# Rescheduling the layer-norm/KV/Q front phase: finer Q-projection groups, batched KV matmuls per stage, and reordered start-up loads

A Trainium2 kernel in raw Bass for eight cores, reviewed for correctness before it was run.

## The reference

~~~python
import numpy as np
import jax
import jax.numpy as jnp
def _softmax(x, axis=-1):
    return jax.nn.softmax(x, axis=axis)
def _gelu(x):
    return jax.nn.gelu(x, approximate=True)
def _silu(x):
    return jax.nn.silu(x)
def _sigmoid(x):
    return jax.nn.sigmoid(x)
def _layernorm(x, axis=-1, eps=1e-5):
    m = jnp.mean(x, axis=axis, keepdims=True)
    v = jnp.var(x, axis=axis, keepdims=True)
    return (x - m) / jnp.sqrt(v + eps)
def _scatter_add(tgt, idx, src, axis=0):
    return tgt.at[idx].add(src)
def _segment_sum(src, seg, n):
    return jax.ops.segment_sum(src, seg, n)
kernel_name = 'mk_sandwich_d1_jaxref_4096_aedf91'
def setup_inputs(seed: int = 0):
    np.random.seed(seed)
    _w = jnp.asarray
    def _L0_attn_setup():
        import jax, jax.numpy as jnp
        import numpy as np
        H = 32
        DH = 128
        WINDOW = 512
        SCALE = 1.0 / float(np.sqrt(DH))
        ROPE_BASE = 10000.0
        def _rope_cache(S, D, base=ROPE_BASE):
            inv_freq = 1.0 / base ** (np.arange(0, D, 2, dtype=np.float32) / D)
            t = np.arange(S, dtype=np.float32)
            f = np.outer(t, inv_freq)
            cos = np.zeros((S, D), dtype=np.float32)
            sin = np.zeros((S, D), dtype=np.float32)
            cos[:, 0::2] = np.cos(f)
            cos[:, 1::2] = np.cos(f)
            sin[:, 0::2] = np.sin(f)
            sin[:, 1::2] = np.sin(f)
            return (jnp.asarray(cos), jnp.asarray(sin))
        def _rotate_half(x):
            h = x.shape[-1] // 2
            return jnp.concatenate([-x[..., h:], x[..., :h]], axis=-1)
        def _sliding_window_attn(Q, K, V, scale, window):
            B, Hh, S, D = Q.shape
            out = jnp.zeros_like(Q)
            half = window // 2
            for i in range(0, S, half):
                end = min(i + window, S)
                Qw = Q[:, :, i:end]
                Kw = K[:, i:end]
                Vw = V[:, i:end]
                scores = jnp.einsum('bhqd,bkd->bhqk', Qw, Kw) * scale
                attn = jax.nn.sigmoid(scores)
                attn = attn / jnp.sum(attn, axis=-1, keepdims=True)
                wout = jnp.einsum('bhqk,bkd->bhqd', attn, Vw)
                if i == 0:
                    out = out.at[:, :, i:end].set(wout)
                else:
                    oe = min(i + half, S)
                    alpha = jnp.linspace(0.0, 1.0, oe - i, dtype=Q.dtype).reshape(1, 1, -1, 1)
                    blended = (1.0 - alpha) * out[:, :, i:oe] + alpha * wout[:, :, :oe - i]
                    out = out.at[:, :, i:oe].set(blended)
                    if oe < end:
                        out = out.at[:, :, oe:end].set(wout[:, :, oe - i:])
            return out
        key = jax.random.key(seed)
        k0, k1, k2, k3, k4 = jax.random.split(key, 5)
        B, S, HD = (8, 1024, 4096)
        x = jax.random.normal(k0, (B, S, HD), dtype=jnp.float32)
        Wq = jax.random.normal(k1, (HD, HD), dtype=jnp.float32) * 0.02
        Wk = jax.random.normal(k2, (DH, HD), dtype=jnp.float32) * 0.02
        Wv = jax.random.normal(k3, (DH, HD), dtype=jnp.float32) * 0.02
        Wo = jax.random.normal(k4, (HD, HD), dtype=jnp.float32) * 0.02
        return {'x': x, 'Wq': Wq, 'Wk': Wk, 'Wv': Wv, 'Wo': Wo}
    _L0_attn_in = _L0_attn_setup()
    def _L0_ffn_setup():
        import jax, jax.numpy as jnp
        import numpy as np
        R = 16
        ALPHA = 32
        SCALING = ALPHA / R
        E = 8
        TOP_K = 2
        key = jax.random.key(seed)
        ks = jax.random.split(key, 5)
        B, S, D = (4, 2048, 4096)
        x = jax.random.normal(ks[0], (B, S, D), dtype=jnp.float32)
        base_W = jax.random.normal(ks[1], (D, D), dtype=jnp.float32) * 0.02
        router_W = jax.random.normal(ks[2], (E, D), dtype=jnp.float32) * 0.02
        lora_A = jax.random.normal(ks[3], (E, D, R), dtype=jnp.float32) * 0.02
        lora_B = jax.random.normal(ks[4], (E, R, D), dtype=jnp.float32) * 0.02
        return {'x': x, 'base_W': base_W, 'router_W': router_W, 'lora_A': lora_A, 'lora_B': lora_B}
    _L0_ffn_in = _L0_ffn_setup()
    _d = {
        "L0_attn_x": _L0_attn_in["x"],
        "L0_attn_Wq": _L0_attn_in["Wq"],
        "L0_attn_Wk": _L0_attn_in["Wk"],
        "L0_attn_Wv": _L0_attn_in["Wv"],
        "L0_attn_Wo": _L0_attn_in["Wo"],
        "L0_ffn_base_W": _L0_ffn_in["base_W"],
        "L0_ffn_router_W": _L0_ffn_in["router_W"],
        "L0_ffn_lora_A": _L0_ffn_in["lora_A"],
        "L0_ffn_lora_B": _L0_ffn_in["lora_B"],
    }
    _x0 = _d["L0_attn_x"]
    _d["L0_attn_x"] = jax.random.normal(jax.random.fold_in(jax.random.key(seed), 1), (2, 4096, 4096), dtype=_x0.dtype)
    del _x0
    return _d
def reference(L0_attn_x, L0_attn_Wq, L0_attn_Wk, L0_attn_Wv, L0_attn_Wo, L0_ffn_base_W, L0_ffn_router_W, L0_ffn_lora_A, L0_ffn_lora_B):
    def _L0_attn_ref(x, Wq, Wk, Wv, Wo):
        import jax, jax.numpy as jnp
        import numpy as np
        H = 32
        DH = 128
        WINDOW = 512
        SCALE = 1.0 / float(np.sqrt(DH))
        ROPE_BASE = 10000.0
        def _rope_cache(S, D, base=ROPE_BASE):
            inv_freq = 1.0 / base ** (np.arange(0, D, 2, dtype=np.float32) / D)
            t = np.arange(S, dtype=np.float32)
            f = np.outer(t, inv_freq)
            cos = np.zeros((S, D), dtype=np.float32)
            sin = np.zeros((S, D), dtype=np.float32)
            cos[:, 0::2] = np.cos(f)
            cos[:, 1::2] = np.cos(f)
            sin[:, 0::2] = np.sin(f)
            sin[:, 1::2] = np.sin(f)
            return (jnp.asarray(cos), jnp.asarray(sin))
        def _rotate_half(x):
            h = x.shape[-1] // 2
            return jnp.concatenate([-x[..., h:], x[..., :h]], axis=-1)
        def _sliding_window_attn(Q, K, V, scale, window):
            B, Hh, S, D = Q.shape
            out = jnp.zeros_like(Q)
            half = window // 2
            for i in range(0, S, half):
                end = min(i + window, S)
                Qw = Q[:, :, i:end]
                Kw = K[:, i:end]
                Vw = V[:, i:end]
                scores = jnp.einsum('bhqd,bkd->bhqk', Qw, Kw) * scale
                attn = jax.nn.sigmoid(scores)
                attn = attn / jnp.sum(attn, axis=-1, keepdims=True)
                wout = jnp.einsum('bhqk,bkd->bhqd', attn, Vw)
                if i == 0:
                    out = out.at[:, :, i:end].set(wout)
                else:
                    oe = min(i + half, S)
                    alpha = jnp.linspace(0.0, 1.0, oe - i, dtype=Q.dtype).reshape(1, 1, -1, 1)
                    blended = (1.0 - alpha) * out[:, :, i:oe] + alpha * wout[:, :, :oe - i]
                    out = out.at[:, :, i:oe].set(blended)
                    if oe < end:
                        out = out.at[:, :, oe:end].set(wout[:, :, oe - i:])
            return out
        B, S, HD = x.shape
        Q = (x @ Wq.T).reshape(B, S, H, DH).transpose(0, 2, 1, 3)
        K = x @ Wk.T
        V = x @ Wv.T
        cos, sin = _rope_cache(S, DH)
        Qr = Q * cos + _rotate_half(Q) * sin
        Kr = K * cos + _rotate_half(K) * sin
        out = _sliding_window_attn(Qr, Kr, V, SCALE, WINDOW)
        out = out.transpose(0, 2, 1, 3).reshape(B, S, HD)
        return out @ Wo.T
    def _L0_ffn_ref(x, base_W, router_W, lora_A, lora_B):
        import jax, jax.numpy as jnp
        import numpy as np
        R = 16
        ALPHA = 32
        SCALING = ALPHA / R
        E = 8
        TOP_K = 2
        base = jnp.einsum('bsd,od->bso', x, base_W)
        logits = jnp.einsum('bsd,ed->bse', x, router_W)
        probs = jax.nn.softmax(logits.astype(jnp.float32), axis=-1)
        top_vals, top_idx = jax.lax.top_k(probs, TOP_K)
        rw = top_vals / jnp.sum(top_vals, axis=-1, keepdims=True)
        w_dense = jnp.sum(jax.nn.one_hot(top_idx, E, dtype=rw.dtype) * rw[..., None], axis=-2).astype(x.dtype)
        mid = jnp.einsum('bsd,edr->bser', x, lora_A)
        mid = mid * w_dense[..., None]
        inc = jnp.einsum('bser,erd->bsd', mid, lora_B)
        return base + inc * SCALING
    x = L0_attn_x
    x = x + _layernorm(_L0_attn_ref(_layernorm(x, axis=-1), L0_attn_Wq, L0_attn_Wk, L0_attn_Wv, L0_attn_Wo), axis=-1)
    x = x + _layernorm(_L0_ffn_ref(_layernorm(x, axis=-1), L0_ffn_base_W, L0_ffn_router_W, L0_ffn_lora_A, L0_ffn_lora_B), axis=-1)
    return x
~~~

## The kernel before

This version passed the check below.

Parts that the change does not touch are left out, as marked.

~~~python
import contextlib
import numpy as np
import concourse.bass as bass
import concourse.mybir as mybir
from concourse.bass_utils import run_bass_kernel_spmd
F32 = mybir.dt.float32
BF16 = mybir.dt.bfloat16
AF = mybir.ActivationFunctionType
ALU = mybir.AluOpType
AX = mybir.AxisListType
D = 4096
DH = 128
H = 32
TOWN = 1024
TEXT = 1536
NT = 8
NTX = 12
EPS = 1e-5
SCALE = 1.0 / float(np.sqrt(DH))
NCORES = 8
WO_SLABS = [(512 * i, 512) for i in range(7)] + [(3584, 256), (3840, 256)]
BASE_SLABS = [(512 * i, 512) for i in range(6)] + [(3584, 256), (3072, 512), (3840, 256)]
def _rope_cache(S=4096, Dh=DH, base=10000.0):
# ... lines 24 to 29 left out
    sin[:, 0::2] = np.sin(f); sin[:, 1::2] = np.sin(f)
    return cos, sin
class Sem:
    __slots__ = ("h", "n", "name")
# ... lines 34 to 37 left out
ENGINES = ("sync", "gpsimd", "tensor", "vector", "scalar")
class Prog:
# ... lines 40 to 42 left out
    def sem(self, name):
        return Sem(self.nc.alloc_semaphore(name=name), name)
    def op(self, eng, fn, waits=(), inc=None, inc_by=1):
        if inc is not None:
            inc.n += inc_by
        self.ops[eng].append((fn, tuple(waits), inc, inc_by))
    def emit(self):
        block = self.nc.Block()
        with block:
            for eng_name in ENGINES:
                oplist = self.ops[eng_name]
                def make(oplist):
                    def body(eng):
                        for fn, waits, inc, inc_by in oplist:
                            for s, v in waits:
                                if v > 0:
                                    eng.wait_ge(s.h, v)
                            inst = fn(eng)
                            if inc is not None:
                                inst.then_inc(inc.h, inc_by)
                    return body
                getattr(block, eng_name)(make(oplist))
def tok(s):
    return (s, s.n)
def build_program():
    nc = bass.Bass("TRN2", target_bir_lowering=False)
    def din(name, shape, dt=F32):
        return nc.dram_tensor(name, list(shape), dt, kind="ExternalInput").ap()
# ... lines 71 to 78 left out
    kcs = din("kcs", (TEXT, 2 * DH))
    vmask = din("vmask", (128, NTX))
    alpha_in = din("alpha_in", (128, 16))
    identity = din("identity", (128, 128))
    out_hbm = nc.dram_tensor("out", [TOWN, D], F32, kind="ExternalOutput").ap()
    x1_dram = nc.dram_tensor("x1_scratch", [TOWN, D], BF16, kind="Internal").ap()
    BASE = 16384 + 64
    CONST = BASE
    R2 = BASE + 2560
    R1 = R2 + 65536
    W = R1 + 65536
    SCR = W + 65536
    def sb(name, shape, dt, off):
        return nc.alloc_sbuf_tensor_at(name, list(shape), dt, offset=off)
    identB = sb("identB", (128, 128), BF16, CONST)
    alpha_s = sb("alpha_s", (128, 16), F32, CONST + 256)
    vmask_s = sb("vmask_s", (128, NTX), F32, CONST + 320)
    urs = sb("urs", (128, 32), F32, CONST + 384)
    st = sb("st", (128, NT, 8, 6), F32, CONST + 704)
# ... lines 98 to 120 left out
    krT = sb("krT", (128, TEXT), BF16, SCR)
    v_aug = sb("v_aug", (128, NTX, 130), BF16, SCR + 3072)
    ct1 = [sb(f"ct1_{i}", (128, 128), F32, SCR + 6208 + 512 * i) for i in range(4)]
    ct2 = [sb(f"ct2_{i}", (128, 128), F32, SCR + 8256 + 512 * i) for i in range(4)]
    cbl = [sb(f"cbl_{i}", (128, 128), BF16, SCR + 10304 + 256 * i) for i in range(4)]
    QR_OFF = [W + 16384, W + 18432, W + 30720, SCR + 11328]
# ... lines 127 to 132 left out
    SLOT_OFF = [W + 49152, W + 57344, W, W + 8192, W + 16384, W + 24576, W + 32768, W + 40960]
# ... lines 134 to 144 left out
    ps_all = es.enter_context(nc.psum_tensor("ps_all", [128, 4096], F32))
    ps = [ps_all[:, 512 * i:512 * (i + 1)] for i in range(8)]
    P = Prog(nc)
# ... lines 148 to 152 left out
    s_kcs = [P.sem(f"s_kcs{i}") for i in range(4)]
    s_wkv = P.sem("s_wkv")
    s_wq = [P.sem(f"s_wq{i}") for i in range(4)]
    s_f = P.sem("s_f")
# ... lines 157 to 165 left out
    s_kev = P.sem("s_kev")
    s_q = P.sem("s_q")
    s_rm = P.sem("s_rmul")
    s_rp = P.sem("s_rp")
# ... lines 170 to 177 left out
    s_ae = P.sem("s_ae")
    P.op("gpsimd", lambda e: e.dma_start(out=identB[:, :], in_=identity[:, :]), inc=s_id, inc_by=16)
    ID_READY = tok(s_id)
    P.op("scalar", lambda e: e.dma_start(out=vmask_s[:, :], in_=vmask[:, :]), inc=s_vm, inc_by=16)
    VM_READY = tok(s_vm)
    P.op("scalar", lambda e: e.dma_start(out=alpha_s[:, :], in_=alpha_in[:, :]), inc=s_c, inc_by=16)
    C_READY = tok(s_c)
    def use_table(func):
        P.op("scalar", lambda e: e.activation(out=small[:, 60:72], in_=vmask_s[:, :], func=func),
             waits=[VM_READY])
    ORDER = [2, 3, 4, 5, 6, 7, 8, 9, 0, 1, 10, 11]
    xap_tok, t1_tok, krp_tok, x_half = {}, {}, {}, {}
    def load_x(i):
        buf, ext = i % 3, ORDER[i]
        x_half[i] = []
        for k in range(2):
            P.op("sync", lambda e, k=k: e.dma_start(
                    out=xst[buf][:, 2048 * k:2048 * (k + 1)],
                    in_=x_ext[ext * 128:(ext + 1) * 128, 2048 * k:2048 * (k + 1)]),
                 waits=([xap_tok[i - 3]] if i >= 3 and k == 0 else []), inc=s_x[buf][k], inc_by=16)
            x_half[i].append(tok(s_x[buf][k]))
    kcs_tok = {}
    def load_kcs(i):
        buf, ext = i % 4, ORDER[i]
        P.op("sync", lambda e: e.dma_start(out=kcs_s[buf][:, :], in_=kcs[ext * 128:(ext + 1) * 128, :]),
             waits=([krp_tok[i - 4]] if i >= 4 else []), inc=s_kcs[buf], inc_by=16)
        kcs_tok[i] = tok(s_kcs[buf])
    ln1_in = {}
    def ln1_stats(i):
        buf, q = i % 3, i & 1
        for k in range(8):
            P.op("vector", lambda e, k=k: e.bn_stats(st[:, q, k, :], xst[buf][:, 512 * k:512 * (k + 1)]),
                 waits=([x_half[i][k // 4]] if k % 4 == 0 else []), inc=(s_f if k == 7 else None))
        P.op("vector", lambda e: e.bn_aggr(mv[q], st[:, q, :, :]),
             waits=[tok(s_f)] + ([xap_tok[i - 2]] if i >= 2 else []), inc=s_f)
        P.op("vector", lambda e: e.tensor_scalar(lnv[q], mv[q][:, 1:2], EPS, None, ALU.add),
             waits=[tok(s_f)], inc=s_f)
        P.op("vector", lambda e: e.tensor_scalar(mv[q][:, 0:1], mv[q][:, 0:1], -1.0, None, ALU.mult), inc=s_f)
        ln1_in[i] = tok(s_f)
    def ln1_apply(i):
# ... lines 218 to 222 left out
        P.op("scalar", lambda e: e.activation(out=negmr[q], in_=mv[q][:, 0:1], func=AF.Copy, scale=rstd[q]),
             waits=[tok(s_fa)], inc=s_fa)
        P.op("scalar", lambda e: e.activation(out=xn[q][:, :], in_=xst[buf][:, :], func=AF.Identity,
                                              scale=rstd[q], bias=negmr[q]),
             waits=[tok(s_fa)] + t1_tok.get(i - 2, []), inc=s_xap)
        xap_tok[i] = tok(s_xap)
    def ln1_view(i):
        ext = ORDER[i]
        if 2 <= ext < 10:
            return lambda d0, d1: ln1T[:, d0:d1, (ext - 2) * 128:(ext - 1) * 128]
        return lambda d0, d1: halo[i & 1][:, d0:d1, :]
    T1_BANK = [0, 1, 7]
    t1_free = [[], [], []]
    ev_tok, kv_tok = {}, {}
    def ln1_tr(i, g):
        q, bk = i & 1, g % 3
        pb = ps[T1_BANK[bk]].bitcast(BF16)
        for k in range(8):
            dt = 8 * g + k
            P.op("tensor", lambda e, k=k, dt=dt: e.transpose(
                    pb[:, k * 128:(k + 1) * 128], xn[q][:, dt * 128:(dt + 1) * 128], identB[:, :]),
                 waits=([xap_tok[i], ID_READY] + t1_free[bk]) if k == 0 else [],
                 inc=(s_t1 if k == 7 else None))
        t1_tok[i] = [tok(s_t1)]
        src = pb.rearrange("p (a b) -> p a b", a=8)
        dst = ln1_view(i)(8 * g, 8 * g + 8)
        halo_free = [kv_tok[i - 2]] if ORDER[i] in (10, 11) and g == 0 else []
        if g < 3:
            P.op("scalar", lambda e: e.activation(out=dst, in_=src, func=AF.Copy),
                 waits=[tok(s_t1)] + halo_free, inc=s_t1a)
            t1_free[bk] = [tok(s_t1a)]
            ev_tok.setdefault(i, []).append(tok(s_t1a))
    def ln1_ev3(i):
        pb = ps[T1_BANK[0]].bitcast(BF16)
        src = pb.rearrange("p (a b) -> p a b", a=8)
        dst = ln1_view(i)(24, 32)
        halo_free = [kv_tok[i - 2]] if ORDER[i] in (10, 11) else []
        P.op("vector", lambda e: e.tensor_copy(dst, src), waits=t1_tok[i] + halo_free, inc=s_t1v)
        t1_free[0] = [tok(s_t1v)]
        ev_tok[i].append(tok(s_t1v))
    kvb_free = [[], []]
    def kv_mm(i, d0, d1):
        bk = i & 1
        view = ln1_view(i)
        for d in range(d0, d1):
            P.op("tensor", lambda e, d=d: e.matmul(
                    ps[2 + bk][:, 0:256], view(d, d + 1), wkv_s[:, d, :], start=(d == 0), stop=(d == 31)),
                 waits=([WKV_READY] + ev_tok[i] + kvb_free[bk]) if d == 0 else [],
                 inc=(s_kv if d == 31 else None))
        if d1 == 32:
            kv_tok[i] = tok(s_kv)
    ktp_tok = {}
    def k_rope(i):
        bk, ext = i & 1, ORDER[i]
        kb = ps[2 + bk]
        cs = kcs_s[i % 4]
        P.op("vector", lambda e: e.tensor_mul(km1[bk][:, :], kb[:, 0:128], cs[:, 0:128]),
             waits=[kv_tok[i], kcs_tok[i]] + ktp_tok.get(i - 2, []))
        P.op("vector", lambda e: e.tensor_mul(km2[bk][:, 0:64], kb[:, 64:128], cs[:, 128:192]))
        P.op("vector", lambda e: e.tensor_mul(km2[bk][:, 64:128], kb[:, 0:64], cs[:, 192:256]), inc=s_krp)
        krp_tok[i] = tok(s_krp)
        P.op("vector", lambda e: e.tensor_copy(v_aug[:, ext, 1:129], kb[:, 128:256]), inc=s_vcp)
        kvb_free[bk] = [tok(s_vcp)]
    def k_tr(i):
        bk, ext = i & 1, ORDER[i]
        P.op("tensor", lambda e: e.matmul(ps[6][:, 0:128], km1[bk][:, :], identB[:, :], start=True, stop=False),
             waits=[krp_tok[i], tok(s_kev)])
        P.op("tensor", lambda e: e.matmul(ps[6][:, 0:128], km2[bk][:, :], identB[:, :], start=False, stop=True),
             inc=s_ktp)
        ktp_tok[i] = [tok(s_ktp)]
        P.op("scalar", lambda e: e.activation(out=krT[:, ext * 128:(ext + 1) * 128], in_=ps[6][:, 0:128],
                                              func=AF.Copy),
             waits=[tok(s_ktp)], inc=s_kev)
    wq_val, wq_done = {}, {}
    def wq_slot(h):
        return [2, 3, 2, 3][h] if h < 4 else [0, 1, 2, 3][(h - 4) % 4]
    def load_wq(h, waits):
        sl = wq_slot(h)
        P.op("gpsimd", lambda e: e.dma_start(out=wslot[sl][:, :], in_=wqp[h, :, :]),
             waits=waits, inc=s_wq[sl], inc_by=16)
        wq_val[h] = tok(s_wq[sl])
    qb_free = [[], []]
    s_tok, rp_tok = {}, {}
    Q_JOBS = [(0, 0), (1, 0), (0, 1), (1, 1)] + [(h, hf) for h in range(2, H) for hf in range(2)]
    def q_group(n):
        j, g = n // 4, n % 4
        h, hf = Q_JOBS[j]
        bk = j & 1
        reg = ps[4 + bk][:, :]
        wt = wslot[wq_slot(h)]
        for d in range(8 * g, 8 * g + 8):
            ws = []
            if g == 0 and d == 0:
                ws = qb_free[bk] + [wq_val[h]]
                if h == 0:
                    ws = ws + [x for i in range(4 * hf, 4 * hf + 4) for x in ev_tok[i]]
            P.op("tensor", lambda e, d=d: e.matmul(
                    reg, wt[:, d * 128:(d + 1) * 128], ln1T[:, d, 512 * hf:512 * (hf + 1)],
                    start=(d == 0), stop=(d == 31)),
                 waits=ws, inc=(s_q if d == 31 else None))
        if g == 3 and hf == 1:
            wq_done[h] = tok(s_q)
        return (h, hf, bk, tok(s_q)) if g == 3 else None
    def q_rope(job):
        h, hf, bk, ready = job
        reg = ps[4 + bk]
        cols = slice(512 * hf, 512 * (hf + 1))
        P.op("vector", lambda e: e.tensor_mul(qm1[:, :], reg, cosT_s[:, cols]),
             waits=[ready, CS_READY, tok(s_rp)])
        P.op("vector", lambda e: e.tensor_mul(qm2[0:64, :], reg[64:128, :], sinS_s[64:128, cols]))
        P.op("vector", lambda e: e.tensor_mul(qm2[64:128, :], reg[0:64, :], sinS_s[0:64, cols]),
             inc=s_rm)
        qb_free[bk] = [tok(s_rm)]
        P.op("vector", lambda e: e.tensor_add(qrT[h % 4][:, cols], qm1[:, :], qm2[:, :]),
             waits=[tok(s_rm)] + ([s_tok[4 * (h - 4) + 2 * hf + 1]] if h >= 4 else []), inc=s_rp)
        rp_tok[(h, hf)] = tok(s_rp)
    pending = []
    q_pos = [0]
    wq_late = []
    def q_next():
        if q_pos[0] >= 4 * len(Q_JOBS):
            return
        job = q_group(q_pos[0])
        q_pos[0] += 1
        if job is not None:
            pending.append(job)
            h = job[0]
            if job[1] == 1:
                nxt = h + 2 if h < 2 else h + 4
                if nxt in (6, 7):
                    wq_late.append(nxt)
                elif nxt < H:
                    load_wq(nxt, [wq_done[h]])
                else:
                    slot_free[nxt - H] = [wq_done[h]]
                    load_piece(nxt - H)
    def ropes():
        while pending:
            q_rope(pending.pop(0))
    use_table(AF.Exp)
    load_x(0)
    for h4 in range(2):
        P.op("gpsimd", lambda e, h4=h4: e.dma_start(
                out=wkv_s[:, 16 * h4:16 * (h4 + 1), :],
                in_=wkv[:, 4096 * h4:4096 * (h4 + 1)].rearrange("p (d c) -> p d c", d=16)),
             waits=([x_half[0][1]] if h4 == 0 else []), inc=s_wkv, inc_by=16)
    WKV_READY = tok(s_wkv)
    P.op("gpsimd", lambda e: e.dma_start(out=cosT_s[:, :], in_=cosT[:, :]), inc=s_cs, inc_by=16)
    P.op("gpsimd", lambda e: e.dma_start(out=sinS_s[:, :], in_=sinS[:, :]), inc=s_cs, inc_by=16)
    CS_READY = tok(s_cs)
    load_kcs(0)
    load_x(1)
    load_kcs(1)
    load_x(2)
    load_kcs(2)
    load_kcs(3)
    def start_stage(i):
        if i >= 1 and i - 1 < NTX:
            for g in range(3):
                ln1_tr(i - 1, g)
        if i >= 2:
            kv_mm(i - 2, 0, 32)
        if i >= 1 and i - 1 < NTX:
            ln1_tr(i - 1, 3)
            ln1_ev3(i - 1)
        if i >= 2:
            k_rope(i - 2)
            if i + 2 < NTX:
                load_kcs(i + 2)
        if i + 1 < NTX:
            ln1_stats(i + 1)
        if i < NTX:
            ln1_apply(i)
            if i + 3 < NTX:
                load_x(i + 3)
        if i == 1:
            load_wq(0, [x_half[2][1]])
        if i == 4:
            load_wq(1, [x_half[5][1]])
        if i == NTX:
            load_wq(4, t1_tok[NTX - 1])
            load_wq(5, t1_tok[NTX - 1])
    ln1_stats(0)
    Q_AHEAD = 32
    for i in range(NTX + 2):
        start_stage(i)
        if i >= 3 and i - 3 < NTX:
            k_tr(i - 3)
        if i == NTX:
            use_table(AF.Sigmoid)
        if i >= 4:
            for _ in range(2 if i < 8 else 4):
                if q_pos[0] < Q_AHEAD:
                    q_next()
            ropes()
    for h in wq_late:
        load_wq(h, [wq_done[h - 4]])
    k_tr(NTX - 1)
    while q_pos[0] < Q_AHEAD:
        q_next()
    ropes()
    KR_READY = tok(s_kev)
    KV_DONE = tok(s_kv)
    V_READY = tok(s_vcp)
    for col in (0, 129):
        P.op("vector", lambda e, col=col: e.tensor_copy(v_aug[:, :, col], vmask_s[:, :]),
             waits=[VM_READY], inc=s_vcp)
    V1_READY = tok(s_vcp)
    T1_DONE = t1_tok[NTX - 1] + ev_tok[NTX - 1]
    sg_free = [[], [], []]
    ps_sc_free = [list(T1_DONE) + kvb_free[0] + kvb_free[1]]
    av_free = [[KR_READY], [KR_READY]]
    at_free = [[V_READY]]
    cbl_free = [[], [], [], []]
    sg_tok, av_tok, cc_tok, ae_tok = {}, {}, {}, {}
    def scores(k):
        h, c = k // 4, k % 4
        for j in range(6):
            ws = []
            if j == 0:
                ws = ps_sc_free[0] + [rp_tok[(h, c // 2)]] + ([KR_READY] if k == 0 else [])
            P.op("tensor", lambda e, j=j: e.matmul(
                    ps[j // 2][:, (j % 2) * 256:(j % 2) * 256 + 256],
                    krT[:, 256 * c + 128 * j:256 * c + 128 * j + 128],
                    qrT[h % 4][:, 256 * c:256 * c + 256], start=True, stop=True),
                 waits=ws, inc=(s_sc if j == 5 else None))
        s_tok[k] = tok(s_sc)
    def sigmoid(k):
        b = k % 3
        P.op("scalar", lambda e: e.activation(out=sig[b][:, :], in_=ps_all[:, 0:1536], func=AF.Sigmoid,
                                              scale=SCALE),
             waits=[s_tok[k]] + sg_free[b] + ([KV_DONE] if k == 0 else []), inc=s_sg)
        ps_sc_free[0] = [tok(s_sg)]
        sg_tok[k] = tok(s_sg)
    def attn_v(k):
        c, b = k % 4, k % 3
        for qh in range(2):
            for j in range(6):
                o0, o1, v0, v1 = [(0, 129, 1, 130), (128, 258, 0, 130), (257, 386, 0, 129)][j // 2]
                ws = []
                if j == 0:
                    ws = av_free[qh] + ([sg_tok[k]] if qh == 0 else []) + ([V1_READY] if k == 0 else [])
                P.op("tensor", lambda e, j=j, qh=qh, o0=o0, o1=o1, v0=v0, v1=v1: e.matmul(
                        ps[6 + qh][:, o0:o1],
                        sig[b][:, j * 256 + qh * 128:j * 256 + qh * 128 + 128],
                        v_aug[:, 2 * c + j, v0:v1], start=(j == 0), stop=(j == 5),
                        skip_group_check=True),
                     waits=ws, inc=(s_av if j == 5 else None))
        av_tok[k] = tok(s_av)
        sg_free[b] = [tok(s_av)]
    av2 = ps_all[:, 3072:4096].rearrange("p (b c) -> p b c", b=2)
    def combine(k):
        c, q = k % 4, k & 1
        o = 16 * q
        ur = urs[:, o:o + 4].rearrange("p (b c) -> p b c", b=2)
        uu = urs[:, o + 4:o + 8].rearrange("p (b c) -> p b c", b=2)
        P.op("vector", lambda e: e.reciprocal(ur, av2[:, :, 128:258:129]), waits=[av_tok[k]], inc=s_u)
        P.op("vector", lambda e: e.tensor_mul(uu, ur, alpha_s[:, 4 * c:4 * c + 4].rearrange(
                "p (b c) -> p b c", b=2)), waits=[tok(s_u), C_READY], inc=s_u)
        u_ready = tok(s_u)
        P.op("vector", lambda e: e.tensor_add(urs[:, o + 8:o + 10], uu[:, :, 0], uu[:, :, 1]),
             waits=[u_ready], inc=s_u)
        u2_ready = tok(s_u)
        for qh in range(2):
            i = 2 * q + qh
            P.op("scalar", lambda e, i=i, qh=qh: e.activation(
                    out=ct1[i][:, :], in_=ps[6 + qh][:, 0:128], func=AF.Copy,
                    scale=urs[:, o + 4 + 2 * qh:o + 5 + 2 * qh]),
                 waits=[u_ready], inc=s_ca)
            ca = tok(s_ca)
            P.op("vector", lambda e, i=i, qh=qh: e.scalar_tensor_tensor(
                    ct2[i][:, :], ps[6 + qh][:, 129:257], urs[:, o + 8 + qh:o + 9 + qh], ct1[i][:, :],
                    ALU.mult, ALU.add),
                 waits=[ca, u2_ready], inc=s_cb)
            P.op("vector", lambda e, i=i, qh=qh: e.scalar_tensor_tensor(
                    cbl[i][:, :], ps[6 + qh][:, 258:386], urs[:, o + 5 + 2 * qh:o + 6 + 2 * qh], ct2[i][:, :],
                    ALU.mult, ALU.add),
# ... lines 500 to 503 left out
    def attn_tr(k):
        h, c, q = k // 4, k % 4, k & 1
        for qh in range(2):
            P.op("tensor", lambda e, qh=qh: e.transpose(
                    at_pb[:, qh * 128:(qh + 1) * 128], cbl[2 * q + qh][:, :], identB[:, :]),
                 waits=([cc_tok[k]] + at_free[0]) if qh == 0 else [], inc=(s_at if qh == 1 else None))
        cbl_free[2 * q] = [tok(s_at)]
        cbl_free[2 * q + 1] = [tok(s_at)]
# ... lines 512 to 516 left out
    def slab_pieces(widths, first_piece):
        out, i = [], first_piece
        for c0, w in widths:
# ... lines 520 to 524 left out
            out.append(lst)
        return out
    WO_P = slab_pieces(WO_SLABS, 0)
    BA_P = slab_pieces(BASE_SLABS, 32)
# ... lines 529 to 556 left out
    slot_free = [[] for _ in range(8)]
    def load_piece(i, extra=()):
        sl = i % 8
        P.op("gpsimd", lambda e: e.dma_start(out=wslot[sl][:, :], in_=wall[i, :, :]),
             waits=list(slot_free[sl]) + list(extra), inc=s_w[sl], inc_by=16)
        w_val[i] = tok(s_w[sl])
    rid_free = [[], []]
    rid_val = {}
    def load_rider(s):
        par = s & 1
        c0, w = BASE_SLABS[s]
        P.op("gpsimd", lambda e: e.dma_start(out=rid[par][:, 0:w], in_=b_all[:, c0:c0 + w]),
             waits=rid_free[par], inc=s_rid[par], inc_by=16)
        rid_val[s] = tok(s_rid[par])
    bank_free = [[] for _ in range(8)]
    bank_i = [0]
    def take_bank():
        b = bank_i[0] % 4
        bank_i[0] += 1
        return b
    def proj_mms(reg, lhsT, t, pieces, d0, d1, first_waits, is_last_tile, is_first_tile,
                 close):
        for d in range(d0, d1):
            i, lo, ndt, w = [q for q in pieces if q[1] <= d < q[1] + q[2]][0]
            rhs = wslot[i % 8][:, (d - lo) * w:(d - lo + 1) * w]
            ws = list(first_waits) if d == d0 else []
            if is_first_tile and d == lo:
                ws.append(w_val[i])
            end = close and d == 31
            rel = is_last_tile and d == lo + ndt - 1
            inc = s_grp if end else (s_wrel if rel else None)
            P.op("tensor", lambda e, rhs=rhs, d=d: e.matmul(
                    reg, lhsT[:, d, t * 128:(t + 1) * 128], rhs,
                    start=(d == 0), stop=(end and d == 31)),
                 waits=ws, inc=inc)
            if rel and inc is not None:
                slot_free[i % 8] = [tok(inc)]
    def evac_group(b, w, dst):
        reg = ps[b][:, 0:w]
        P.op("scalar", lambda e: e.activation(out=dst, in_=reg, func=AF.Copy),
             waits=[tok(s_grp)], inc=s_gev)
        bank_free[b] = [tok(s_gev)]
        return tok(s_gev)
    stats_in = {}
    def emit_stats(t, k, src, waits):
        P.op("vector", lambda e: e.bn_stats(st[:, t, k, :], src), waits=waits, inc=s_lnd)
        stats_in[t] = tok(s_lnd)
    def wo_group(s, t):
        c0, w = WO_SLABS[s]
        if s == 0 and t < 2:
            b, d0 = 4 + t, FILL_D
        else:
            b, d0 = take_bank(), 0
        proj_mms(ps[b][:, 0:w], attn_T, t, WO_P[s], d0, 32, bank_free[b] + ([ATTN_READY] if s == 0 else []),
                 t == NT - 1, t == 0, True)
        ev = evac_group(b, w, proj[:, t, c0:c0 + w])
        if s < 7:
            emit_stats(t, s, proj[:, t, c0:c0 + w], [ev])
        return ev
    def ln_head(t, waits, q):
        P.op("vector", lambda e: e.bn_aggr(mv[q][:, :], st[:, t, :, :]), waits=list(waits), inc=s_lnd)
        P.op("vector", lambda e: e.tensor_scalar(lnv[q][:, :], mv[q][:, 1:2], EPS, None, ALU.add),
             waits=[tok(s_lnd)], inc=s_lnd)
        P.op("scalar", lambda e: e.activation(out=lnv[q][:, :], in_=lnv[q][:, :], func=AF.Ln),
             waits=[tok(s_lnd)], inc=s_lna)
        P.op("scalar", lambda e: e.activation(out=rstd[q][:, :], in_=lnv[q][:, :], func=AF.Exp, scale=-0.5),
             waits=[tok(s_lna)], inc=s_lna)
        return tok(s_lna)
    def ln_shift(q, rs):
        P.op("vector", lambda e: e.tensor_scalar(negmr[q][:, :], mv[q][:, 0:1], rstd[q][:, :], -1.0,
                                                 ALU.mult, ALU.mult),
             waits=[rs], inc=s_lnd)
        return tok(s_lnd)
    NSTEP = 4 * H
    FILL_D = 30
    fill = [(t, d) for lo, hi in ((0, 24), (24, FILL_D)) for t in range(2) for d in range(lo, hi)]
    for k in range(NSTEP + 2):
        if k < NSTEP:
            scores(k)
        if k >= 2:
            combine(k - 2)
        if k < NSTEP:
            sigmoid(k)
        ropes()
        if k < NSTEP:
            while q_pos[0] < min(4 * len(Q_JOBS), Q_AHEAD + (224 * (k + 1) + 124) // 125):
                q_next()
        if k >= 125:
            for t, d in fill[12 * (k - 125):12 * (k - 124)]:
                proj_mms(ps[4 + t][:, 0:512], attn_T, t, WO_P[0], d, d + 1,
                         (qb_free[t] + [ae_tok[4 * FILL_D - 1]]) if d == 0 else [], False, t == 0, False)
        if 1 <= k <= NSTEP:
            attn_v(k - 1)
        if k >= 2:
            attn_tr(k - 2)
    ATTN_READY = tok(s_ae)
    PS_FREE = [ATTN_READY]
    SCR_FREE = [ATTN_READY]
    for sl in (4, 5):
        slot_free[sl] = [tok(s_rp), s_tok[NSTEP - 1]]
    for sl in (6, 7):
        slot_free[sl] = [av_tok[NSTEP - 1]]
    for b in range(4):
        bank_free[b] = list(PS_FREE)
    for i in range(4, 8):
        load_piece(i)
    P.op("gpsimd", lambda e: e.dma_start(out=ar_s[:, :, :], in_=ar_all.rearrange("p (d c) -> p d c", d=32)),
         waits=SCR_FREE, inc=s_ar, inc_by=16)
    AR_READY = tok(s_ar)
    load_rider(0)
    load_rider(1)
    for s in range(7):
        for t in range(NT):
            wo_group(s, t)
        for i, _, _, _ in (BA_P[0] if s == 6 else WO_P[7] + WO_P[8] if s == 5 else WO_P[s + 2]):
            load_piece(i)
    for t in range(NT):
        wo_group(7, t)
    xr_free = [list(slot_free[4]), list(slot_free[5])]
    xr_val = {}
    def load_xr(t):
        par = t & 1
        P.op("gpsimd", lambda e: e.dma_start(out=xr[par][:, :], in_=x_ext[(t + 2) * 128:(t + 3) * 128, :]),
             waits=xr_free[par], inc=s_xr[par], inc_by=16)
        xr_val[t] = tok(s_xr[par])
    last_ev = {}
    rs_a, rs_c, x1_tok, sp_tok, xn_tok, t2_tok, mg_tok = {}, {}, {}, {}, {}, {}, {}
    def w_last(t):
        last_ev[t] = wo_group(8, t)
    def st_a(t):
        emit_stats(t, 7, proj[:, t, 3584:4096], [last_ev[t]])
        rs_a[t] = ln_head(t, [stats_in[t]], 0)
    def st_b(t):
        nm = ln_shift(0, rs_a[t])
        P.op("vector", lambda e: e.tensor_scalar(proj[:, t, :], proj[:, t, :], rstd[0][:, :], negmr[0][:, :],
                                                 ALU.mult, ALU.add),
             waits=[nm], inc=s_n1)
        par = t & 1
        P.op("vector", lambda e: e.tensor_add(proj[:, t, :], proj[:, t, :], xr[par][:, :]),
             waits=[tok(s_n1), xr_val[t]], inc=s_x1)
        x1_tok[t] = tok(s_x1)
        xr_free[par] = [x1_tok[t]]
        P.op("sync", lambda e: e.dma_start(out=x1_dram[t * 128:(t + 1) * 128, :], in_=proj[:, t, :]),
             waits=[x1_tok[t]], inc=s_sp[par], inc_by=16)
        sp_tok[t] = tok(s_sp[par])
    def st_c(t):
        for k in range(8):
            emit_stats(t, k, proj[:, t, 512 * k:512 * (k + 1)], [x1_tok[t]] if k == 0 else [])
        rs_c[t] = ln_head(t, [stats_in[t]], 1)
    def st_d(t):
        nm = ln_shift(1, rs_c[t])
        P.op("vector", lambda e: e.tensor_scalar(proj[:, t, :], proj[:, t, :], rstd[1][:, :], negmr[1][:, :],
                                                 ALU.mult, ALU.add),
             waits=[nm, sp_tok[t]], inc=s_xn)
        xn_tok[t] = tok(s_xn)
    t2_free = [list(bank_free[4]), list(bank_free[5])]
    def tr_group(t, g):
        bk = g & 1
        pb = ps[4 + bk].bitcast(BF16)
        for k in range(8):
            dt = 8 * g + k
            P.op("tensor", lambda e, k=k, dt=dt: e.transpose(
                    pb[:, k * 128:(k + 1) * 128], proj[:, t, dt * 128:(dt + 1) * 128], identB[:, :]),
                 waits=([xn_tok[t]] + t2_free[bk]) if k == 0 else [],
                 inc=(s_t2 if k == 7 else None))
        P.op("scalar", lambda e: e.activation(
                out=ln2T[:, 8 * g:8 * g + 8, t * 128:(t + 1) * 128],
                in_=pb.rearrange("p (a b) -> p a b", a=8), func=AF.Copy),
             waits=[tok(s_t2)], inc=s_t2e)
        t2_free[bk] = [tok(s_t2e)]
        t2_tok[t] = tok(s_t2e)
    rbank_free = [list(PS_FREE)]
    rsb_free = [[]]
    def router_mm(t):
        for d in range(32):
            P.op("tensor", lambda e, d=d: e.matmul(
                    ps[6][:, 0:136], ln2T[:, d, t * 128:(t + 1) * 128], ar_s[:, d, :],
                    start=(d == 0), stop=(d == 31)),
                 waits=([t2_tok[t], AR_READY] + rbank_free[0]) if d == 0 else [],
                 inc=(s_rm if d == 31 else None))
        P.op("scalar", lambda e: e.activation(out=rsb[:, :], in_=ps[6][:, 0:136], func=AF.Copy),
             waits=[tok(s_rm)] + rsb_free[0], inc=s_rme)
        rbank_free[0] = [tok(s_rme)]
    def router_chain(t):
        lg = rsb[:, 128:136]
        P.op("vector", lambda e: e.max(mx8[:, :], lg), waits=[tok(s_rme)], inc=s_rch)
        P.op("vector", lambda e: e.tensor_scalar(dlog[:, :], lg, mx8[:, 0:1], None, ALU.subtract),
             waits=[tok(s_rch)], inc=s_rch)
        P.op("scalar", lambda e: e.activation(out=edl[:, :], in_=dlog[:, :], func=AF.Exp),
# ... lines 746 to 769 left out
    def base_close(s, t, b, extra):
# ... lines 771 to 775 left out
        if t == NT - 1:
            rid_free[par] = [tok(s_grp)]
        return evac_group(b, w, proj[:, t, c0:c0 + w])
    def base_group(s, t):
        b = take_bank()
        proj_mms(ps[b][:, 0:BASE_SLABS[s][1]], ln2T, t, BA_P[s], 0, 32, bank_free[b] + [t2_tok[t]],
                 t == NT - 1, t == 0, False)
        return base_close(s, t, b, [])
    def w_split(t):
        b = take_bank()
# ... lines 786 to 790 left out
        def done():
            last_ev[t] = evac_group(b, w, proj[:, t, c0:c0 + w])
        return part, done
    LEAD = 4
    load_xr(0)
# ... lines 796 to 855 left out
    def load_x1(t, c):
        i = 4 * (t & 1) + c
        P.op("gpsimd", lambda e: e.dma_start(
                out=x1c[i][:, :], in_=x1_dram[t * 128:(t + 1) * 128, 1024 * c:1024 * (c + 1)]),
             waits=x1_free[i] + ([sp_tok[NT - 2], sp_tok[NT - 1]] if t == 0 and c == 0 else []),
             inc=s_x1l[i], inc_by=16)
        x1_val[(t, c)] = tok(s_x1l[i])
    out_bufs = []
# ... lines 864 to 869 left out
    def fin_apply(t, c):
# ... lines 871 to 876 left out
        zq[(t, c)] = (dst, tok(s_z), o)
        if c == 3 and t < 6:
            for k in range(2):
                out_bufs.append((oprj[t][:, 1024 * k:1024 * (k + 1)], [tok(s_z)], s_ox[2 * t + k]))
    def fin_add(t, c):
# ... lines 882 to 886 left out
        P.op("sync", lambda e: e.dma_start(
                out=out_hbm[t * 128:(t + 1) * 128, c * 1024:(c + 1) * 1024], in_=dst),
             waits=[tok(s_za)], inc=o, inc_by=16)
        out_bufs.append((dst, [tok(o)], o))
        if t + 2 < NT:
# ... lines 892 to 909 left out
    for t in range(NT):
# ... lines 911 to 919 left out
        for c in range(4):
            if t == 0 and c >= 2:
                fin_add(0, c - 2)
            fin_apply(t, c)
# ... lines 924 to 927 left out
    es.close()
    return nc
def _host_inputs(inputs):
    x = np.asarray(inputs["L0_attn_x"])
# ... lines 932 to 935 left out
    def col_blocks(wt, w):
        n = wt.shape[1]
        return wt.reshape(32, 128, n // w, w).transpose(2, 1, 0, 3).reshape(n // w, 128, 32 * w)
    wqp = np.ascontiguousarray(col_blocks(Wq.T, 128))
    wkv = np.ascontiguousarray(col_blocks(np.concatenate([Wk.T, Wv.T], axis=1), 256)[0])
    woT = Wo.T
    baseT = baseW.T
    def pieces(wt, slabs):
        out = []
        for c0, w in slabs:
            ndt = 4096 // w
            for k in range(32 // ndt):
                blk = wt[k * ndt * 128:(k + 1) * ndt * 128, c0:c0 + w]
                out.append(blk.reshape(ndt, 128, w).transpose(1, 0, 2).reshape(128, 4096))
        return out
    wall = np.stack(pieces(woT, WO_SLABS) + pieces(baseT, BASE_SLABS))
    a_cols = loraA.transpose(1, 0, 2).reshape(D, 128)
# ... lines 953 to 959 left out
    for core in range(NCORES):
        b, q = core // 4, core % 4
        t0 = 1024 * q
        x_ext_a = np.zeros((TEXT, D), dtype=np.float32)
        lo = max(0, t0 - 256); hi = min(4096, t0 + 1280)
        x_ext_a[lo - (t0 - 256): hi - (t0 - 256)] = x[b, lo:hi]
        own = slice(t0, t0 + TOWN)
# ... lines 967 to 969 left out
        kcs_a[lo - (t0 - 256): hi - (t0 - 256)] = np.concatenate(
            [cos[lo:hi], -sin[lo:hi, :64], sin[lo:hi, 64:]], axis=1)
        vmask_a = np.ones((128, NTX), dtype=np.float32)
        if q == 3:
            vmask_a[:, 10:12] = 0.0
        alpha_a = np.zeros((128, 16), dtype=np.float32)
        for c in range(4):
            a = lin.copy()
            if q == 0 and c == 0:
                a = np.ones(256, dtype=np.float32)
            for qh in range(2):
# ... lines 981 to 986 left out
        })
    return in_maps
def kernel(**inputs):
    in_maps = _host_inputs(inputs)
# ... lines 991 to 993 left out
    for core in range(NCORES):
        b, q = core // 4, core % 4
        out[b, 1024 * q:1024 * (q + 1)] = res.results[core]["out"]
    return out
~~~

## The change

The change reorganises the start of the kernel so that x tiles and the first Q weight arrive before the KV weights, and K/V projection work is deferred to stages 5 to 13 through an explicit `KV_AT` table. K transposes follow one stage later through `KT_AT`, and early Q-projection work is placed by `Q_AT`. Q projection is split into groups of four contraction steps instead of eight, so that it interleaves more finely with the attention loop while keeping the same overall pace.

~~~diff
--- before.py
+++ after.py
@@ -304,14 +304,14 @@
     qb_free = [[], []]
     s_tok, rp_tok = {}, {}
     Q_JOBS = [(0, 0), (1, 0), (0, 1), (1, 1)] + [(h, hf) for h in range(2, H) for hf in range(2)]
     def q_group(n):
-        j, g = n // 4, n % 4
+        j, g = n // 8, n % 8
         h, hf = Q_JOBS[j]
         bk = j & 1
         reg = ps[4 + bk][:, :]
         wt = wslot[wq_slot(h)]
-        for d in range(8 * g, 8 * g + 8):
+        for d in range(4 * g, 4 * g + 4):
             ws = []
             if g == 0 and d == 0:
                 ws = qb_free[bk] + [wq_val[h]]
                 if h == 0:
@@ -319,11 +319,11 @@
             P.op("tensor", lambda e, d=d: e.matmul(
                     reg, wt[:, d * 128:(d + 1) * 128], ln1T[:, d, 512 * hf:512 * (hf + 1)],
                     start=(d == 0), stop=(d == 31)),
                  waits=ws, inc=(s_q if d == 31 else None))
-        if g == 3 and hf == 1:
+        if g == 7 and hf == 1:
             wq_done[h] = tok(s_q)
-        return (h, hf, bk, tok(s_q)) if g == 3 else None
+        return (h, hf, bk, tok(s_q)) if g == 7 else None
     def q_rope(job):
         h, hf, bk, ready = job
         reg = ps[4 + bk]
         cols = slice(512 * hf, 512 * (hf + 1))
@@ -339,9 +339,9 @@
     pending = []
     q_pos = [0]
     wq_late = []
     def q_next():
-        if q_pos[0] >= 4 * len(Q_JOBS):
+        if q_pos[0] >= 8 * len(Q_JOBS):
             return
         job = q_group(q_pos[0])
         q_pos[0] += 1
         if job is not None:
@@ -360,59 +360,62 @@
         while pending:
             q_rope(pending.pop(0))
     use_table(AF.Exp)
     load_x(0)
+    load_x(1)
+    load_x(2)
+    load_wq(0, [x_half[1][1]])
     for h4 in range(2):
         P.op("gpsimd", lambda e, h4=h4: e.dma_start(
                 out=wkv_s[:, 16 * h4:16 * (h4 + 1), :],
                 in_=wkv[:, 4096 * h4:4096 * (h4 + 1)].rearrange("p (d c) -> p d c", d=16)),
-             waits=([x_half[0][1]] if h4 == 0 else []), inc=s_wkv, inc_by=16)
+             waits=([x_half[2][1]] if h4 == 0 else []), inc=s_wkv, inc_by=16)
     WKV_READY = tok(s_wkv)
     P.op("gpsimd", lambda e: e.dma_start(out=cosT_s[:, :], in_=cosT[:, :]), inc=s_cs, inc_by=16)
     P.op("gpsimd", lambda e: e.dma_start(out=sinS_s[:, :], in_=sinS[:, :]), inc=s_cs, inc_by=16)
     CS_READY = tok(s_cs)
-    load_kcs(0)
-    load_x(1)
-    load_kcs(1)
-    load_x(2)
-    load_kcs(2)
-    load_kcs(3)
+    KV_AT = {5: [0, 1], 6: [2, 3], 7: [4, 5], 8: [6], 9: [7], 10: [8], 11: [9], 12: [10], 13: [11]}
+    KT_AT = {s + 1: KV_AT[s] for s in KV_AT}
+    Q_AT = {4: 8, 6: 4, 7: 4}
     def start_stage(i):
         if i >= 1 and i - 1 < NTX:
             for g in range(3):
                 ln1_tr(i - 1, g)
-        if i >= 2:
-            kv_mm(i - 2, 0, 32)
-        if i >= 1 and i - 1 < NTX:
+        for n, j in enumerate(KV_AT.get(i, [])):
+            kv_mm(j, 0, 32)
+            if n == 0 and i - 1 < NTX:
+                ln1_tr(i - 1, 3)
+                ln1_ev3(i - 1)
+            k_rope(j)
+            if j + 4 < NTX:
+                load_kcs(j + 4)
+        if i not in KV_AT and i >= 1:
             ln1_tr(i - 1, 3)
             ln1_ev3(i - 1)
-        if i >= 2:
-            k_rope(i - 2)
-            if i + 2 < NTX:
-                load_kcs(i + 2)
         if i + 1 < NTX:
             ln1_stats(i + 1)
         if i < NTX:
             ln1_apply(i)
             if i + 3 < NTX:
                 load_x(i + 3)
-        if i == 1:
-            load_wq(0, [x_half[2][1]])
+        if i == 2:
+            for j in range(4):
+                load_kcs(j)
         if i == 4:
-            load_wq(1, [x_half[5][1]])
+            load_wq(1, [x_half[4][1]])
         if i == NTX:
             load_wq(4, t1_tok[NTX - 1])
             load_wq(5, t1_tok[NTX - 1])
+        for j in KT_AT.get(i, []):
+            k_tr(j)
     ln1_stats(0)
-    Q_AHEAD = 32
+    Q_AHEAD = 64
     for i in range(NTX + 2):
         start_stage(i)
-        if i >= 3 and i - 3 < NTX:
-            k_tr(i - 3)
         if i == NTX:
             use_table(AF.Sigmoid)
         if i >= 4:
-            for _ in range(2 if i < 8 else 4):
+            for _ in range(Q_AT.get(i, 0) if i < 8 else 8):
                 if q_pos[0] < Q_AHEAD:
                     q_next()
             ropes()
     for h in wq_late:
@@ -638,9 +641,9 @@
         if k < NSTEP:
             sigmoid(k)
         ropes()
         if k < NSTEP:
-            while q_pos[0] < min(4 * len(Q_JOBS), Q_AHEAD + (224 * (k + 1) + 124) // 125):
+            while q_pos[0] < min(8 * len(Q_JOBS), Q_AHEAD + (448 * (k + 1) + 124) // 125):
                 q_next()
         if k >= 125:
             for t, d in fill[12 * (k - 125):12 * (k - 124)]:
                 proj_mms(ps[4 + t][:, 0:512], attn_T, t, WO_P[0], d, d + 1,
~~~

## The check

The check is the build for the chip, then a run in the instruction-level simulator with its race detector on. The run must end, and the outputs must be finite and agree with the reference within bounds. The ways it can end:

A. it passes
B. a data race: two accesses to the same memory (SBUF, PSUM or DRAM) that nothing orders, a PSUM bank conflict among them
C. a semaphore race: a wait that different increments can meet, or an increment or clear that is not ordered with a wait and can change what the wait sees
D. deadlock or hang: instructions wait on each other for ever, whether the build finds the cycle, the simulator stops, or the run times out
E. NaN or inf turns up in an output or on the way
F. wrong values: finite, but they differ from the reference by more than the check allows
G. a read of memory that was never written or still holds another tile's data, or an access out of bounds
H. the build refuses the kernel: no space, an operand or instruction that the hardware rules do not allow, or a check of the builder such as low-precision accumulation
I. the chip stops the program with an error

## The review, before the run

**Q group arithmetic: safe.** There are 64 jobs of 8 groups, and `d` runs over `4g..4g+3`. `g == 7` coincides with `d == 31`, so `s_q` still increments once per job. The front phase takes 8 groups at stage 4, 4 at stage 6, 4 at stage 7, then 8 at each of stages 8 to 13. That totals 64 = `Q_AHEAD`.
- Job (0,0) at stage 4 needs `ev_tok[0..3]`, and tile 3 is transposed at stage 4. Job (0,1) at stage 8 needs tiles 4..7, all present.
- In the attention loop, `64 + ceil(448(k+1)/125)` reaches 505 at k=122. Job 62 (504 groups) is therefore roped at k=123, before `scores(124)`. Job 63 finishes at k=124, is roped at 125 and used at 126. No key is missing.

**Loads: safe.** The new waits on `load_wq(0)` and wkv depend only on x loads already queued. `load_kcs(j + 4)` follows `k_rope(j)` and waits on `krp_tok[j]`. The sync queue can stall there, but that wait depends only on work emitted earlier, so there is no cycle.

**KV PSUM banks 2 and 3: safe.** `kv_mm(j)` waits on `kvb_free[bk]`, which `k_rope(j-2)` sets in an earlier stage. Every `ev_tok[j]` exists by its `KV_AT` stage.

**Halo buffers: safe.** `ln1_tr(10)` at stage 11 needs `kv_tok[8]` (stage 10). `ln1_tr(11)` at stage 12 needs `kv_tok[9]` (stage 11).

**T1 banks and bank 6: safe.** `ln1_ev3` still follows `ln1_tr(i-1, 3)` once per stage. `k_tr` waits on the latest `s_kev`. `k_tr(11)` is issued after the loop, since `KT_AT[14]` is never reached.

**km1/km2: least trusted.** These are pairs indexed by `bk = i & 1`. `k_rope` (vector) writes them and `k_tr` (tensor) reads them. The explicit wait against overwriting is `ktp_tok.get(i - 2, [])` in `k_rope`, a lookup made when the code is emitted, with an empty default.

In the old order, `k_rope(i)` was emitted at stage i+2 and `k_tr(i-2)` at stage i+1, so the token existed. In the new order:
- Stage 5 emits `k_rope(0)` and `k_rope(1)`, filling both pairs.
- Stage 6 emits `k_rope(2)` and `k_rope(3)` inside the `KV_AT` loop. `k_tr(0)` and `k_tr(1)` come only at the end of `start_stage(6)`.
- When `k_rope(2)` is emitted, `ktp_tok` has no entry 0. It carries no wait on the reader of `km1[0]`/`km2[0]`. The same holds for `k_rope(3)` against `k_tr(1)`.

No other edge orders them. `k_rope(2)` waits on `kv_tok[2]` and `kcs_tok[2]`. `k_tr(0)` sits later in the tensor queue, after `kv_mm(3)`, and waits only on `krp_tok[0]` (`s_krp >= 1`, met by `k_rope(0)`); its `s_kev` value is 0 and is skipped. So a vector write and a tensor read of `km1[0]` are unordered.

In likely timing, `k_rope(2)` runs under `kv_mm(3)`'s 32 matmuls and lands first. Then `krT` for ext tile 2 would receive the K of ext tile 4.

The same hole recurs at stage 7 (`k_rope(4)`, `k_rope(5)` against `k_tr(2)`, `k_tr(3)`) and at stage 8 (`k_rope(6)` against `k_tr(4)`). From `k_rope(7)` on, the token exists again.

Adding the wait through `ktp_tok` without moving the code would not do. `k_tr(0)` is emitted after `k_rope(2)`, so its token does not yet exist. For such a lookup to give the wait, the transposes of the previous batch must be emitted before the ropes of the next, or the km buffers must be four deep.

The values would also be wrong, but the race detector should stop the run at the unordered access before outputs are compared.

Chances: A 3%, B 87%, C 1%, D 2%, E 0.5%, F 5%, G 0.5%, H 0.5%, I 0.5%.

Forecast: B

## The result

The version failed with a data race.

~~~text
RaceCondition: Single-core race (core 0)
READ(km1_0_65) without proper synchronization with prior op WRITE(km1_0_65) which is DVE instruction #96, but this READ is only synchronized with DVE instructions through #83.
Prior Instruction I-13040 : DVE TensorTensor out=[dt.bfloat16@km1_0_65_set:[[128, 128], [1, 128]]] in=[dt.float32@ps_all_set+1024:[[4096, 128], [1, 128]], dt.float32@kcs2_63_set:[[256, 128], [1, 128]]] op=AluOpType.mult 
Current Instruction I-1041 :  PE Matmult out=[dt.float32@ps_all_set+3072:[[4096, 128], [1, 128]]] in=[dt.bfloat16@identB_43_set:[[128, 128], [1, 128]], dt.bfloat16@km1_0_65_set:[[128, 128], [1, 128]]] start_tensor_calc=True stop_tensor_calc=False tile_size=(128, 128) tile_position=(0, 0) 
~~~

## The repair

A later version passed the same check. Against the failing version:

~~~diff
--- before.py
+++ after.py
@@ -374,18 +374,20 @@
     P.op("gpsimd", lambda e: e.dma_start(out=sinS_s[:, :], in_=sinS[:, :]), inc=s_cs, inc_by=16)
     CS_READY = tok(s_cs)
     KV_AT = {5: [0, 1], 6: [2, 3], 7: [4, 5], 8: [6], 9: [7], 10: [8], 11: [9], 12: [10], 13: [11]}
     KT_AT = {s + 1: KV_AT[s] for s in KV_AT}
     Q_AT = {4: 8, 6: 4, 7: 4}
     def start_stage(i):
         if i >= 1 and i - 1 < NTX:
             for g in range(3):
                 ln1_tr(i - 1, g)
+        for j in KT_AT.get(i, []):
+            k_tr(j)
         for n, j in enumerate(KV_AT.get(i, [])):
             kv_mm(j, 0, 32)
             if n == 0 and i - 1 < NTX:
                 ln1_tr(i - 1, 3)
                 ln1_ev3(i - 1)
             k_rope(j)
             if j + 4 < NTX:
                 load_kcs(j + 4)
         if i not in KV_AT and i >= 1:
@@ -399,20 +401,18 @@
                 load_x(i + 3)
         if i == 2:
             for j in range(4):
                 load_kcs(j)
         if i == 4:
             load_wq(1, [x_half[4][1]])
         if i == NTX:
             load_wq(4, t1_tok[NTX - 1])
             load_wq(5, t1_tok[NTX - 1])
-        for j in KT_AT.get(i, []):
-            k_tr(j)
     ln1_stats(0)
     Q_AHEAD = 64
     for i in range(NTX + 2):
         start_stage(i)
         if i == NTX:
             use_table(AF.Sigmoid)
         if i >= 4:
             for _ in range(Q_AT.get(i, 0) if i < 8 else 8):
                 if q_pos[0] < Q_AHEAD:
~~~

## Which parts matter

Each of these was run through the same check:

- only the part of the repair at lines 383 to 383 (from `for n, j in enumerate(KV_AT.get(i, [])):`) of the failing version: failed with a data race, as before
- only the part of the repair at lines 408 to 409 (from `for j in KT_AT.get(i, []):`) of the failing version: read memory that it had not written, or went out of bounds ("RuntimeError: Attempt to read data for sbuf tensor krT_69 (id: 32) accessed memory that's uninitialized")

## Why

**The fault.** `km1` and `km2` are pairs indexed by `bk = i & 1`. `k_rope(i)` (vector) writes a pair and `k_tr(i)` (tensor) reads it. The guard against writing a pair too early is the wait list in `k_rope`:

`waits=[kv_tok[i], kcs_tok[i]] + ktp_tok.get(i - 2, [])`

The lookup happens while the program is being written out. It yields a wait only if `k_tr(i - 2)` was already emitted; otherwise it silently yields nothing.

Before the change, `k_rope(i)` was emitted in stage i+2 and `k_tr(i-2)` in stage i+1, so the entry existed. The change batches ropes through `KV_AT` and puts the transposes at the end of `start_stage`:

- Stage 5 emits `k_rope(0)` and `k_rope(1)`.
- Stage 6 emits `kv_mm(2)`, `k_rope(2)`, `kv_mm(3)`, `k_rope(3)`, and only then `k_tr(0)`, `k_tr(1)`.

When `k_rope(2)` is emitted, `ktp_tok` has no entry 0. Its write of `km1[0]` therefore waits for no reader. In the other direction, `k_tr(0)` waits only for `krp_tok[0]`, because `s_kev` is still 0.

**The message, counted out.** Vector instructions:

- The shown code gives 11 per `ln1_stats`, 1 per `ln1_ev3`, and 4 each per `k_rope` and `q_rope`.
- Through stage 4 this is 6·11 + 4 + 4 = 74. Stage 4's eight Q groups finish one job, which accounts for one `q_rope`.
- In stage 5, `ln1_ev3(4)` is #75, `k_rope(0)` is #76–79, `k_rope(1)` is #80–83 and `ln1_stats(6)` is #84–94.
- In stage 6, `ln1_ev3(5)` is #95, and the first multiply of `k_rope(2)` is #96, the write named in the message.

The operands agree. `ps_all` offset 1024 is bank 2 and `kcs2` is buffer 2, which fits i = 2. The read writes offset 3072, which is bank 6, with start set and stop clear: the first matmul of a `k_tr`.

"Only through #83" also fits. `kv_mm(3)`, earlier in the tensor queue, waits on `kvb_free[1]`, the `s_vcp` count raised by #83. The count assumes that the left-out lines of `ln1_apply` hold no vector work. The match of bank, buffer and both numbers supports that.

The same missing entry affects `k_rope(3)` to `k_rope(6)`. From `k_rope(7)` on, the entry exists again. The run reported none of those.

**The repair.** It moves the `KT_AT` loop ahead of the `KV_AT` loop. `k_tr(0)` and `k_tr(1)` are now emitted before `k_rope(2)` and `k_rope(3)`, so `ktp_tok.get(i - 2, [])` returns real `s_ktp` waits. The vector engine cannot overwrite a pair until its transpose has completed. This is a cure, since it adds a true ordering edge.

Both halves of the move are needed, as the part runs show:

- Adding the early loop alone leaves the late loop in place, so each transpose up to `k_tr(10)` is emitted twice. The late copy still reads pairs that the new ropes overwrite, and the race remains.
- Deleting the late loop alone leaves only `k_tr(NTX - 1)`. The other `krT` columns are never written, which is the uninitialised read reported.

The Q groups of four, `Q_AHEAD`, the load order and the `KV_AT` batching stand unchanged in the passing version and are not the fault.

**Not settled.** No run compared output values for the failing version. The later unordered pairs were derived from the code and were not reported.

## On a chip

It could do harm: the Trainium skill's "Trainium Architecture — The Big Picture" states that engines run their own instruction streams in parallel and meet only through semaphores, and the code puts none between this write and this read. If the write lands first, `k_tr(0)` puts rotated K of tile `ORDER[2]` into the `krT` columns of tile `ORDER[0]`, giving wrong attention; which order a chip would take was not run.

## The review in hindsight

The review was right, in cause and in letter. The deciding step was reading `ktp_tok.get(i - 2, [])` as a lookup "made when the code is emitted, with an empty default", and then comparing the emission stage of `k_rope(2)` with that of `k_tr(0)` under `KV_AT` and `KT_AT`. It named the pair `k_rope(2)` against `k_tr(0)` on `km1[0]`, which is the access reported, and listed the later trips as well.

It also said that the transposes of the previous batch must be emitted before the ropes of the next, which is the repair that passed. Its alternative of buffers four deep was not run.

One small gap: "No other edge orders them" was argued from the two operations' own waits and the queue position of `k_tr(0)`, without the wait of `kv_mm(3)`. The tensor queue also inherits ordering from `kv_mm(3)`, whose wait on `kvb_free[1]` covers the vector engine through `k_rope(1)`'s last instruction. That edge falls short of `k_rope(2)`, so the conclusion holds, but it should have been counted; it explains the #83 in the message.

## What to carry to other kernels

When a schedule change moves or batches stages, check every dictionary of wait tokens that is read with an empty default: for each trip, the producing call must already have been emitted, or the wait vanishes without a sign. For each double-buffered pair, write out the emission order of the reader of trip i-2 and the writer of trip i. When the cure is to move an operation, both adding it at the new place and removing it from the old one belong to the fix; here either half alone failed.
